# Hand-ordered drain steps for the last two trips on PE, ACT and DVE, with the final pair's second layer moved to another PSUM buffer

A Trainium2 kernel in raw Bass, reviewed for correctness before it was run.

## The reference

~~~python
import numpy as np
import jax
import jax.numpy as jnp
def _softmax(x, axis=-1):
    return jax.nn.softmax(x, axis=axis)
def _gelu(x):
    return jax.nn.gelu(x, approximate=True)
def _silu(x):
    return jax.nn.silu(x)
def _sigmoid(x):
    return jax.nn.sigmoid(x)
def _layernorm(x, axis=-1, eps=1e-05):
    m = jnp.mean(x, axis=axis, keepdims=True)
    v = jnp.var(x, axis=axis, keepdims=True)
    return (x - m) / jnp.sqrt(v + eps)
def _scatter_add(tgt, idx, src, axis=0):
    return tgt.at[idx].add(src)
def _segment_sum(src, seg, n):
    return jax.ops.segment_sum(src, seg, n)
kernel_name = 'mk_adj_resnorm_d2_adj_r2_b72ab8'
def setup_inputs(seed: int=0):
    np.random.seed(seed)
    _w = jnp.asarray
    def _rec_inputs():
        import jax
        import jax.numpy as jnp
        _gk = jax.random.key(seed)
        x = -0.0002928 + 1 * jax.random.normal(jax.random.fold_in(_gk, 1), (128, 128, 256), jnp.float32)
        _a = jax.random.bernoulli(jax.random.fold_in(_gk, 2), 0.0625, (128, 128, 128))
        _a = jnp.logical_or(_a, jnp.swapaxes(_a, -1, -2))
        _a = jnp.logical_or(_a, jnp.eye(128, dtype=bool))
        _af = _a.astype(jnp.float32)
        _af = _af * jax.random.uniform(jax.random.fold_in(_gk, 3), (128, 128, 128), jnp.float32, 0.05, 1)
        adj = _af
        return (x, adj)
    x, adj = _rec_inputs()
    def _L0_gnn_setup():
        import jax, jax.numpy as jnp
        import numpy as np
        B, N, DIN, DOUT, K = (4, 1024, 256, 256, 3)
        key = jax.random.key(seed)
        ks = jax.random.split(key, 8)
        X = jax.random.normal(ks[0], (B, N, DIN), dtype=jnp.float32)
        A = jax.random.uniform(ks[1], (B, N, N), dtype=jnp.float32)
        Wv = jax.random.normal(ks[2], (DIN, DOUT), dtype=jnp.float32) * 0.02
        bv = jax.random.normal(ks[3], (DOUT,), dtype=jnp.float32) * 0.02
        aw = jax.random.normal(ks[4], (2 * DOUT, 1), dtype=jnp.float32) * 0.05
        ab = jax.random.normal(ks[5], (1,), dtype=jnp.float32) * 0.05
        Wk = jax.random.normal(ks[6], (K, DIN, DOUT), dtype=jnp.float32) * 0.02
        bk = jax.random.normal(ks[7], (K, DOUT), dtype=jnp.float32) * 0.02
        return {'X': X, 'A': A, 'Wv': Wv, 'bv': bv, 'aw': aw, 'ab': ab, 'Wk': Wk, 'bk': bk}
    _L0_gnn_all = _L0_gnn_setup()
    _L0_gnn_in = {k: v for k, v in _L0_gnn_all.items() if k in ('Wv', 'bv', 'aw', 'ab', 'Wk', 'bk')}
    del _L0_gnn_all
    def _L1_gnn_setup():
        import jax, jax.numpy as jnp
        import numpy as np
        EPS = 1e-06
        key = jax.random.key(seed)
        k1, k2, k3 = jax.random.split(key, 3)
        B, N, F, O = (8, 2048, 256, 256)
        x = jax.random.normal(k1, (B, N, F), dtype=jnp.float32)
        adj = jax.random.uniform(k2, (B, N, N), dtype=jnp.float32)
        W = jax.random.normal(k3, (O, 2 * F), dtype=jnp.float32) * (1.0 / np.sqrt(2 * F))
        return {'x': x, 'adj': adj, 'W': W}
    _L1_gnn_all = _L1_gnn_setup()
    _L1_gnn_in = {k: v for k, v in _L1_gnn_all.items() if k in ('W',)}
    del _L1_gnn_all
    return {'x': x, 'adj': adj, 'L0_gnn_Wv': _L0_gnn_in['Wv'], 'L0_gnn_bv': _L0_gnn_in['bv'], 'L0_gnn_aw': _L0_gnn_in['aw'], 'L0_gnn_ab': _L0_gnn_in['ab'], 'L0_gnn_Wk': _L0_gnn_in['Wk'], 'L0_gnn_bk': _L0_gnn_in['bk'], 'L1_gnn_W': _L1_gnn_in['W']}
def reference(x, adj, L0_gnn_Wv, L0_gnn_bv, L0_gnn_aw, L0_gnn_ab, L0_gnn_Wk, L0_gnn_bk, L1_gnn_W):
    import jax
    import jax.numpy as jnp
    def _L0_gnn_ref(X, A, Wv, bv, aw, ab, Wk, bk):
        import jax, jax.numpy as jnp
        import numpy as np
        B, N, DIN, DOUT, K = (4, 1024, 256, 256, 3)
        d = Wv.shape[1]
        Xw = X @ Wv + bv
        sj = Xw @ aw[:d, 0]
        si = Xw @ aw[d:, 0]
        e = jax.nn.leaky_relu(sj[:, None, :] + si[:, :, None] + ab[0], negative_slope=0.2)
        alpha_matrix = A * jnp.exp(e)
        transition = alpha_matrix / (jnp.sum(alpha_matrix, axis=-1, keepdims=True) + 1e-12)
        H = jnp.zeros(X.shape[:-1] + (d,), dtype=X.dtype)
        Xk = X
        for k in range(Wk.shape[0]):
            H = H + Xk @ Wk[k] + bk[k]
            Xk = jnp.einsum('bij,bjd->bid', transition, Xk)
        return jax.nn.relu(H)
    def _L1_gnn_ref(x, adj, W):
        import jax, jax.numpy as jnp
        import numpy as np
        EPS = 1e-06
        deg = jnp.sum(adj, axis=-1, keepdims=True)
        agg = jnp.einsum('bij,bjf->bif', adj, x) / jnp.maximum(deg, EPS)
        cat = jnp.concatenate([x, agg], axis=2)
        out = jnp.einsum('bnf,of->bno', cat, W)
        return jax.nn.relu(out)
    x = _layernorm(x + _L0_gnn_ref(x, adj, L0_gnn_Wv, L0_gnn_bv, L0_gnn_aw, L0_gnn_ab, L0_gnn_Wk, L0_gnn_bk), axis=-1)
    x = _layernorm(x + _L1_gnn_ref(x, adj, L1_gnn_W), axis=-1)
    return x
_drawn_inputs = setup_inputs
def setup_inputs(seed=0):
    import zlib
    import numpy as np
    out = dict(_drawn_inputs(seed))
    spreads = {}
    factors = {'L0_gnn_Wv': 4.412, 'L0_gnn_bv': 23.531, 'L0_gnn_aw': 4.499}
    for name, (base, spread) in spreads.items():
        noise = np.random.default_rng([zlib.crc32(name.encode()), seed]).standard_normal(out[name].shape)
        drawn = base * np.exp(spread * noise) if base else spread * noise
        out[name] = jnp.asarray(drawn.astype(out[name].dtype))
    for name, factor in factors.items():
        out[name] = (out[name] * factor).astype(out[name].dtype)
    return out
~~~

## The kernel before

This version passed the check below.

~~~python
from contextlib import ExitStack
import concourse.bass as bass
from concourse import mybir
ALU = mybir.AluOpType
ACT = mybir.ActivationFunctionType
F32 = mybir.dt.float32
F32R = mybir.dt.float32r
P = 128
D = 256
C = D // P
GP = 2
LEAK = 0.2
LN_EPS = 1e-5
ROW_EPS = 1e-12
DEG_EPS = 1e-6
def wait_count(eng, sem, count):
    if not (isinstance(count, int) and count <= 0):
        eng.wait_ge(sem, count)
def graph_layers_kernel(nc, xt, adj, x, adjt, wk, wvt, awbv, ab, bk, w1, out):
    NP = xt.shape[0]
    LEAD, LAG = 3, 4
    WARM_UP = 12
    LOOP0 = 6
    LOOP1 = NP - LEAD - (NP - LEAD) % 2
    def there(r):
        return not isinstance(r, int) or 0 <= r < NP
    def at(p, n):
        return isinstance(p, int) and p == n
    def steps(eng, step):
        for p in range(-LEAD, LOOP0):
            step(p, p % 2)
        with eng.Fori(LOOP0, LOOP1, 2) as i:
            step(i, 0)
            step(i + 1, 1)
        for p in range(LOOP1, NP + LAG):
            step(p, p % 2)
    def dma_count(r, k):
        return (r - k) * 8 + 16
    with ExitStack() as ctx:
        def sb(name, shape, dt=F32):
            return ctx.enter_context(nc.sbuf_tensor(name, shape, dt))
        def psum(name, shape):
            return ctx.enter_context(nc.psum_tensor(name, shape, F32))
        def sem(name):
            return ctx.enter_context(nc.semaphore(name))
        def sem2(name):
            return [sem(f"{name}_0"), sem(f"{name}_1")]
        ps_m = psum("ps_m", [P, GP, 512])
        ps_z = psum("ps_z", [P, GP, 512])
        ps_q = psum("ps_q", [P, GP, 512])
        ps_x = psum("ps_x", [P, GP, C, P])
        ps_u = psum("ps_u", [P, 2, GP, P])
        ident = sb("ident", [P, P])
        ones = sb("ones", [P, P])
        half = sb("half", [P, GP])
        wk_raw = sb("wk_raw", [P, C, 3 * D])
        w1_raw = sb("w1_raw", [P, C, 2 * D])
        w01_hi = sb("w01_hi", [P, C, 2 * D], F32R)
        w01_lo = sb("w01_lo", [P, C, 2 * D], F32R)
        w2s_hi = sb("w2s_hi", [P, C, D + 2], F32R)
        w2s_lo = sb("w2s_lo", [P, C, D + 2], F32R)
        w1_hi = sb("w1_hi", [P, C, 2 * D], F32R)
        w1_lo = sb("w1_lo", [P, C, 2 * D], F32R)
        wvt_sb = sb("wvt_sb", [P, C, D])
        awbv_sb = sb("awbv_sb", [P, C, 3])
        ws = sb("ws", [P, C, 2])
        cprod = sb("cprod", [P, 4])
        chalf = sb("chalf", [P, 1])
        bk_raw = sb("bk_raw", [P, D])
        bias = sb("bias", [P, D])
        table_out = sb("table_out", [P, 1])
        xt_raw = sb("xt_raw", [P, 2, GP * C * P])
        adj_sb = sb("adj_sb", [P, 2, GP * P])
        x_sb = sb("x_sb", [P, 2, GP * D])
        adjt_raw = sb("adjt_raw", [P, 2, GP * P])
        xt_hi = sb("xt_hi", [P, 2, GP * C * P], F32R)
        xt_lo = sb("xt_lo", [P, 2, GP * C * P], F32R)
        xw2_hi = sb("xw2_hi", [P, 2, GP, D], F32R)
        xw2_lo = sb("xw2_lo", [P, 2, GP, D], F32R)
        score = sb("score", [P, GP, 2])
        e_sum = sb("e_sum", [P, GP, P])
        e_leaky = sb("e_leaky", [P, GP * P])
        e_exp = sb("e_exp", [P, GP, P])
        alpha = sb("alpha", [P, GP, P])
        rowsum = sb("rowsum", [P, GP])
        rowinv = sb("rowinv", [P, GP])
        trans = sb("trans", [P, GP, P])
        tt_hi = sb("tt_hi", [P, GP, P], F32R)
        tt_lo = sb("tt_lo", [P, GP, P], F32R)
        z_hi = sb("z_hi", [P, GP, D], F32R)
        z_lo = sb("z_lo", [P, GP, D], F32R)
        hb = sb("hb", [P, GP, D])
        y1 = sb("y1", [P, GP, D])
        bn6 = sb("bn6", [P, GP, 6])
        mv = sb("mv", [P, GP, 2])
        var1 = sb("var1", [P, GP])
        rstd1 = sb("rstd1", [P, GP])
        x1 = sb("x1", [P, 2, GP, D])
        x1t_hi = sb("x1t_hi", [P, GP, C, P], F32R)
        x1t_lo = sb("x1t_lo", [P, GP, C, P], F32R)
        adjt_hi = sb("adjt_hi", [P, 2, GP * P], F32R)
        adjt_lo = sb("adjt_lo", [P, 2, GP * P], F32R)
        self_sb = sb("self_sb", [P, GP, D])
        q_hi = sb("q_hi", [P, GP, D + 2], F32R)
        q_lo = sb("q_lo", [P, GP, D], F32R)
        deg = sb("deg", [P, GP])
        deginv = sb("deginv", [P, GP])
        o_sum = sb("o_sum", [P, GP, D])
        y2 = sb("y2", [P, 2, GP, D])
        sum2 = sb("sum2", [P, 2, GP])
        nmean2 = sb("nmean2", [P, 2, GP])
        sq_out = sb("sq_out", [P, GP, D])
        sq2 = sb("sq2", [P, 2, GP])
        var2 = sb("var2", [P, 2, GP])
        rstd2 = sb("rstd2", [P, 2, GP])
        shift2 = sb("shift2", [P, 2, GP])
        out_sb = sb("out_sb", [P, 2, GP, D])
        s_sw = sem("score_weights_loaded")
        s_w2_in, s_w01_in, s_w1_in = sem("w2_loaded"), sem("w01_loaded"), sem("w1_loaded")
        s_zero = sem("bias_rows_zeroed")
        s_bk = sem("bias_rows_loaded")
        s_fill = sem("ident_filled")
        s_id = sem("ident_ready")
        s_const = sem("consts_ready")
        s_ws = sem("score_weights_in_psum")
        s_ab = sem("ab_loaded")
        s_bsum, s_bias = sem("bias_sum_in_psum"), sem("bias_ready")
        s_cp = sem("score_const_products")
        s_cs = sem("score_const_in_psum")
        s_dset = sem("dve_setup_chain")
        s_w2s = sem("w2_and_score_weights_split")
        s_w01 = sem("w01_split")
        s_w1 = sem("w1_split")
        s_w01_hi, s_w1_hi = sem("w01_hi_ready"), sem("w1_hi_ready")
        s_chalf = sem("score_const_ready")
        xt_in, adj_in, x_in, adjt_in = sem2("xt_in"), sem2("adj_in"), sem2("x_in"), sem2("adjt_in")
        stored = sem2("out_stored")
        s_xt_hi, s_xt_lo, s_xt_used = sem("xt_hi_ready"), sem2("xt_lo_ready"), sem("xt_used")
        s_xw2 = sem2("xw2_in_psum")
        s_xw2_hi, s_xw2_lo = sem2("xw2_hi_ready"), sem2("xw2_lo_ready")
        s_score = sem("score_ready")
        s_u = sem("src_score_in_psum")
        s_esum, s_leaky, s_exp = sem("e_sum_ready"), sem("e_leaky_ready"), sem("e_exp_ready")
        s_alpha, s_rowinv, s_trans = sem("alpha_ready"), sem("rowinv_ready"), sem("trans_ready")
        s_tt, s_tt_hi, s_tt_lo = sem("tt_in_psum"), sem("tt_hi_ready"), sem("tt_lo_ready")
        s_z, s_z_hi, s_z_lo = sem2("z_in_psum"), sem2("z_hi_ready"), sem2("z_lo_ready")
        s_h = sem2("h_in_psum")
        s_hb, s_y1 = sem("hb_ready"), sem2("y1_ready")
        s_bn, s_mv, s_var1 = sem2("y1_stats"), sem2("mv_ready"), sem("var1_ready")
        s_rstd1 = sem("rstd1_ready")
        s_x1 = sem2("x1_ready")
        s_x1t, s_x1t_hi, s_x1t_lo = sem("x1t_in_psum"), sem2("x1t_hi_ready"), sem("x1t_lo_ready")
        s_adjt_hi, s_adjt_lo = sem("adjt_hi_ready"), sem("adjt_lo_ready")
        s_pq, s_q_hi, s_q_lo, s_self = sem2("x1w_in_psum"), sem2("q_hi_ready"), sem2("q_lo_ready"), sem2("self_ready")
        s_agg = sem2("agg_in_psum")
        s_deg, s_deginv = sem("deg_ready"), sem("deginv_ready")
        s_o = sem2("o_sum_ready")
        s_y2, s_nmean2, s_sq2, s_var2 = sem2("y2_ready"), sem("nmean2_ready"), sem2("sq2_ready"), sem("var2_ready")
        s_rstd2, s_shift2, s_out = sem("rstd2_ready"), sem("shift2_ready"), sem("out_ready")
        block = ctx.enter_context(nc.Block())
        @block.sync
        def _(sp):
            sp.dma_start(wk_raw[:, :, 2 * D:3 * D], wk[:, :, 2 * D:3 * D]).then_inc(s_w2_in, 16)
            def load_xt(r, k):
                wait_count(sp, s_xt_hi, r - 1)
                wait_count(sp, s_xt_lo[1], r - 1)
                sp.dma_start(xt_raw[:, k, :], xt[r]).then_inc(xt_in[k], 16)
            def load_adj(r, k):
                wait_count(sp, s_alpha, r - 1)
                sp.dma_start(adj_sb[:, k, :], adj[r]).then_inc(adj_in[k], 16)
            def load_x(r, k):
                wait_count(sp, s_y1[1], r - 1)
                sp.dma_start(x_sb[:, k, :], x[r]).then_inc(x_in[k], 16)
            def load_adjt(r, k):
                wait_count(sp, s_adjt_hi, r - 1)
                wait_count(sp, s_adjt_lo, r - 1)
                sp.dma_start(adjt_raw[:, k, :], adjt[r]).then_inc(adjt_in[k], 16)
            def store(r, k):
                sp.wait_ge(s_out, r + 1)
                sp.dma_start(out[r], out_sb[:, k, :, :].rearrange("p g d -> p (g d)")).then_inc(stored[k], 16)
            def step(p, k):
                if there(p - 4):
                    store(p - 4, k)
                if at(p, -1):
                    sp.dma_start(w1_raw[:], w1).then_inc(s_w1_in, 16)
                if there(p + 3):
                    load_xt(p + 3, 1 - k)
                if there(p + 2):
                    load_adj(p + 2, k)
                if there(p):
                    load_adjt(p, k)
                if there(p + 1):
                    load_x(p + 1, 1 - k)
            steps(sp, step)
            for k in range(2):
                sp.wait_ge(stored[k], 16 * ((NP + 1 - k) // 2))
        @block.tensor
        def _(pe):
            pe.wait_ge(s_const, 1)
            for _ in range(WARM_UP):
                nc.tensor.matmul(ps_u[:, 0, 0, :], ones[:, :], ones[:, :], start=True, stop=True)
            pe.wait_ge(s_sw, 32)
            for c in range(C):
                for k in range(C):
                    mm = nc.tensor.matmul(ps_m[:, 0, 2 * c:2 * c + 2], wvt_sb[:, k, c * P:(c + 1) * P],
                                          awbv_sb[:, k, 0:2], start=(k == 0), stop=(k == C - 1))
            mm.then_inc(s_ws, 1)
            pe.wait_ge(s_ab, 16)
            pe.wait_ge(s_cp, 1)
            nc.tensor.matmul(ps_z[:, 1, 0:3], ones[:, :], cprod[:, 0:3], start=True, stop=True).then_inc(s_cs, 1)
            pe.wait_ge(s_w2s, 1)
            pe.wait_ge(s_id, 1)
            def halves(acc, st_hi, st_lo, mv_hi, mv_lo, start, stop, wide=None):
                nc.tensor.matmul(acc(mv_hi), st_hi, mv_hi, start=start, stop=False, skip_group_check=True)
                nc.tensor.matmul(acc(mv_lo), st_hi, mv_lo, start=False, stop=False, skip_group_check=True)
                return nc.tensor.matmul(acc(mv_hi), st_lo, mv_hi, start=False, stop=stop, skip_group_check=True)
            def project2(r, k):
                pe.wait_ge(s_xt_hi, r + 1)
                for g in range(GP):
                    pe.wait_ge(s_xt_lo[g], r + 1)
                    wait_count(pe, s_xw2_lo[g], r)
                    for c in range(C):
                        cols = slice((g * C + c) * P, (g * C + c + 1) * P)
                        mm = halves(lambda m: ps_m[:, g, 0:m.shape[-1]], xt_hi[:, k, cols], xt_lo[:, k, cols],
                                    w2s_hi[:, c, :], w2s_lo[:, c, :], c == 0, c == C - 1)
                    mm.then_inc(s_xw2[g], 1)
            def project01(r, k, g):
                wait_count(pe, s_hb, r)
                for c in range(C):
                    cols = slice((g * C + c) * P, (g * C + c + 1) * P)
                    mm = halves(lambda m: ps_z[:, g, 0:m.shape[-1]], xt_hi[:, k, cols], xt_lo[:, k, cols],
                                w01_hi[:, c, :], w01_lo[:, c, :], c == 0, False)
                if g == GP - 1:
                    mm.then_inc(s_xt_used, 1)
            def spread_source(r):
                pe.wait_ge(s_score, r + 1)
                wait_count(pe, s_tt_lo, r)
                for g in range(GP):
                    mm = nc.tensor.transpose(ps_u[:, 0, g, :], score[:, g, 0:1].to_broadcast([P, P]), ident[:, :])
                mm.then_inc(s_u, 1)
            def transpose_t(r):
                pe.wait_ge(s_trans, r + 1)
                for g in range(GP):
                    mm = nc.tensor.transpose(ps_u[:, 1, g, :], trans[:, g, :], ident[:, :])
                mm.then_inc(s_tt, 1)
            def hop1(r, k):
                pe.wait_ge(s_tt_hi, r + 1)
                pe.wait_ge(s_tt_lo, r + 1)
                for g in range(GP):
                    pe.wait_ge(s_xw2_hi[g], r + 1)
                    pe.wait_ge(s_xw2_lo[g], r + 1)
                    halves(lambda m: ps_z[:, g, D:2 * D], tt_hi[:, g, :], tt_lo[:, g, :],
                           xw2_hi[:, k, g, :], xw2_lo[:, k, g, :], False, False).then_inc(s_z[g], 1)
            def hop2(r):
                for g in range(GP):
                    pe.wait_ge(s_z_hi[g], r + 1)
                    pe.wait_ge(s_z_lo[g], r + 1)
                    halves(lambda m: ps_z[:, g, 0:D], tt_hi[:, g, :], tt_lo[:, g, :],
                           z_hi[:, g, :], z_lo[:, g, :], False, True).then_inc(s_h[g], 1)
            def transpose_x1(r, k):
                wait_count(pe, s_x1t_lo, r)
                for g in range(GP):
                    pe.wait_ge(s_x1[g], r + 1)
                    for c in range(C):
                        mm = nc.tensor.transpose(ps_x[:, g, c, :], x1[:, k, g, c * P:(c + 1) * P], ident[:, :])
                mm.then_inc(s_x1t, 1)
            def project_x1(r, g):
                pe.wait_ge(s_x1t_hi[g], r + 1)
                wait_count(pe, s_o[g], r)
                for c in range(C):
                    nc.tensor.matmul(ps_q[:, g, :], x1t_hi[:, g, c, :], w1_hi[:, c, :], start=(c == 0),
                                     stop=False, skip_group_check=True)
                    nc.tensor.matmul(ps_q[:, g, :], x1t_hi[:, g, c, :], w1_lo[:, c, :], start=False,
                                     stop=False, skip_group_check=True)
                pe.wait_ge(s_x1t_lo, r + 1)
                for c in range(C):
                    mm = nc.tensor.matmul(ps_q[:, g, :], x1t_lo[:, g, c, :], w1_hi[:, c, :], start=False,
                                          stop=(c == C - 1), skip_group_check=True)
                mm.then_inc(s_pq[g], 1)
            def aggregate(r, k):
                pe.wait_ge(s_adjt_hi, r + 1)
                pe.wait_ge(s_adjt_lo, r + 1)
                for g in range(GP):
                    pe.wait_ge(s_self[g], r + 1)
                    pe.wait_ge(s_q_hi[g], r + 1)
                    pe.wait_ge(s_q_lo[g], r + 1)
                    cols = slice(g * P, (g + 1) * P)
                    halves(lambda m: ps_q[:, g, 0:m.shape[-1]], adjt_hi[:, k, cols], adjt_lo[:, k, cols],
                           q_hi[:, g, :], q_lo[:, g, :], True, True).then_inc(s_agg[g], 1)
            def step(p, k):
                if there(p + 1):
                    project2(p + 1, 1 - k)
                first = at(p, 0)
                if at(p, -1):
                    pe.wait_ge(s_bk, 16)
                    nc.tensor.matmul(ps_q[:, 0, 0:D], ones[:, :], bk_raw[:, :], start=True,
                                     stop=True).then_inc(s_bsum, 1)
                    spread_source(0)
                    pe.wait_ge(s_w01, 1)
                    project01(0, 0, 0)
                if first:
                    project01(0, 0, 1)
                elif there(p):
                    project01(p, k, 0)
                if there(p - 2) and not at(p, NP - 1):
                    aggregate(p - 2, k)
                if there(p):
                    transpose_t(p)
                    if not first:
                        project01(p, k, 1)
                if at(p, NP - 1):
                    aggregate(p - 2, k)
                if there(p - 1):
                    transpose_x1(p - 1, 1 - k)
                if there(p):
                    hop1(p, k)
                if there(p + 1) and not (at(p, -1)):
                    spread_source(p + 1)
                if at(p, 1):
                    pe.wait_ge(s_w1, 1)
                    pe.wait_ge(s_bias, 1)
                if there(p - 1):
                    project_x1(p - 1, 0)
                if there(p):
                    hop2(p)
                if there(p - 1):
                    project_x1(p - 1, 1)
            steps(pe, step)
        @block.scalar
        def _(act):
            def copy_score(r):
                act.wait_ge(s_xw2[0], r + 1)
                act.wait_ge(s_xw2[1], r + 1)
                wait_count(act, s_u, r)
                nc.scalar.activation(score[:, :, :], ps_m[:, :, D:D + 2], ACT.Identity,
                                     bias=chalf[:, 0:1]).then_inc(s_score, 1)
            def split_xw2(r, k, g):
                wait_count(act, s_z[g], r - 1)
                nc.scalar.activation(xw2_hi[:, k, g, :], ps_m[:, g, 0:D], ACT.Copy).then_inc(s_xw2_hi[g], 1)
            def split_tt(r):
                act.wait_ge(s_tt, r + 1)
                wait_count(act, s_h[1], r)
                nc.scalar.activation(tt_hi[:, :, :], ps_u[:, 1, :, :], ACT.Copy).then_inc(s_tt_hi, 1)
            def split_adjt(r, k):
                act.wait_ge(adjt_in[k], dma_count(r, k))
                wait_count(act, s_agg[1], r - 1)
                nc.scalar.activation(adjt_hi[:, k, :], adjt_raw[:, k, :], ACT.Copy).then_inc(s_adjt_hi, 1)
            def split_x1t(r):
                act.wait_ge(s_x1t, r + 1)
                wait_count(act, s_pq[1], r)
                for g in range(GP):
                    nc.scalar.activation(x1t_hi[:, g, :, :], ps_x[:, g, :, :], ACT.Copy).then_inc(s_x1t_hi[g], 1)
            def add_scores(r):
                act.wait_ge(s_u, r + 1)
                act.wait_ge(s_score, r + 1)
                wait_count(act, s_leaky, r)
                for g in range(GP):
                    a = nc.scalar.activation(e_sum[:, g, :], ps_u[:, 0, g, :], ACT.Identity,
                                             bias=score[:, g, 1:2])
                a.then_inc(s_esum, 1)
            def split_z(r, g):
                act.wait_ge(s_z[g], r + 1)
                wait_count(act, s_h[g], r)
                nc.scalar.activation(z_hi[:, g, :], ps_z[:, g, D:2 * D], ACT.Copy).then_inc(s_z_hi[g], 1)
            def square_y2(r, k):
                act.wait_ge(s_nmean2, r + 1)
                wait_count(act, s_var2, r - 1)
                for g in range(GP):
                    wait_count(act, s_sq2[g], r)
                    nc.scalar.activation(sq_out[:, g, :], y2[:, k, g, :], ACT.Square, bias=nmean2[:, k, g:g + 1],
                                         accum_out=sq2[:, k, g:g + 1]).then_inc(s_sq2[g], 1)
            def split_xt(r, k):
                act.wait_ge(xt_in[k], dma_count(r, k))
                wait_count(act, s_xt_used, r - 1)
                nc.scalar.activation(xt_hi[:, k, :], xt_raw[:, k, :], ACT.Copy).then_inc(s_xt_hi, 1)
            def exponential(r):
                act.wait_ge(s_leaky, r + 1)
                wait_count(act, s_alpha, r)
                nc.scalar.activation(e_exp[:, :, :], e_leaky[:, :].rearrange("p (g n) -> p g n", g=GP),
                                     ACT.Exp).then_inc(s_exp, 1)
            def split_q(r, g):
                act.wait_ge(s_pq[g], r + 1)
                wait_count(act, s_o[g], r)
                nc.scalar.activation(self_sb[:, g, :], ps_q[:, g, 0:D], ACT.Copy).then_inc(s_self[g], 1)
                wait_count(act, s_agg[g], r)
                nc.scalar.activation(q_hi[:, g, 0:D], ps_q[:, g, D:2 * D], ACT.Copy).then_inc(s_q_hi[g], 1)
            def scale_rows(r):
                act.wait_ge(s_rowinv, r + 1)
                wait_count(act, s_tt, r)
                for g in range(GP):
                    a = nc.scalar.activation(trans[:, g, :], alpha[:, g, :], ACT.Copy, scale=rowinv[:, g:g + 1])
                a.then_inc(s_trans, 1)
            act.dma_start(wvt_sb[:], wvt).then_inc(s_sw, 16)
            act.dma_start(awbv_sb[:], awbv).then_inc(s_sw, 16)
            act.dma_start(wk_raw[:, :, 0:2 * D], wk[:, :, 0:2 * D]).then_inc(s_w01_in, 16)
            act.wait_ge(s_const, 1)
            nc.scalar.activation(table_out[:, :], ones[:, 0:1], ACT.Exp)
            def step(p, k):
                filling = isinstance(p, int) and p < 0
                if filling and there(p + 2):
                    split_xt(p + 2, k)
                if filling and p == -1:
                    act.wait_ge(s_w01_in, 16)
                    nc.scalar.activation(w01_hi[:, :, :], wk_raw[:, :, 0:2 * D], ACT.Copy).then_inc(s_w01_hi, 1)
                    act.wait_ge(s_chalf, 1)
                if there(p - 2):
                    split_q(p - 2, 1)
                if there(p + 1):
                    copy_score(p + 1)
                    split_xw2(p + 1, 1 - k, 0)
                    split_xw2(p + 1, 1 - k, 1)
                if filling and p == -1:
                    act.wait_ge(s_w1_in, 16)
                    nc.scalar.activation(w1_hi[:, :, :], w1_raw[:, :, :], ACT.Copy).then_inc(s_w1_hi, 1)
                if there(p):
                    split_tt(p)
                if at(p, 0):
                    split_xt(2, 0)
                if there(p - 1):
                    split_adjt(p - 1, 1 - k)
                if there(p - 3):
                    square_y2(p - 3, 1 - k)
                if there(p - 1):
                    split_x1t(p - 1)
                if there(p):
                    split_z(p, 0)
                    split_z(p, 1)
                if there(p + 1):
                    add_scores(p + 1)
                if not (isinstance(p, int) and p <= 0) and there(p + 2):
                    split_xt(p + 2, k)
                if there(p + 1):
                    exponential(p + 1)
                if there(p - 1):
                    split_q(p - 1, 0)
                if there(p + 1):
                    scale_rows(p + 1)
            steps(act, step)
        @block.gpsimd
        def _(pool):
            nc.gpsimd.memset(cprod[:], 0.0).then_inc(s_zero, 1)
            nc.gpsimd.memset(bk_raw[:], 0.0).then_inc(s_zero, 1)
            pool.wait_ge(s_zero, 2)
            pool.dma_start(cprod[0:1, 2:3], ab).then_inc(s_ab, 16)
            pool.dma_start(bk_raw[0:3, :], bk).then_inc(s_bk, 16)
            nc.gpsimd.memset(ident[:], 0.0).then_inc(s_fill, 1)
            nc.gpsimd.memset(half[:], -0.5).then_inc(s_fill, 1)
            pool.wait_ge(s_fill, 2)
            nc.gpsimd.affine_select(out=ident[:], in_=ident[:], compare_op=ALU.not_equal, fill=1.0, base=0,
                                    pattern=[[-1, P]], channel_multiplier=1).then_inc(s_id, 1)
            def rstd_of_y1(r):
                pool.wait_ge(s_var1, r + 1)
                wait_count(pool, s_x1[1], r)
                nc.gpsimd.tensor_tensor(rstd1[:, :], var1[:, :], half[:, :], ALU.pow).then_inc(s_rstd1, 1)
            def split_adjt(r, k):
                pool.wait_ge(s_adjt_hi, r + 1)
                wait_count(pool, s_agg[1], r - 1)
                nc.gpsimd.tensor_tensor(adjt_lo[:, k, :], adjt_raw[:, k, :], adjt_hi[:, k, :].bitcast(F32),
                                        ALU.subtract).then_inc(s_adjt_lo, 1)
            def y2_scale_ready(r, k):
                wait_count(pool, stored[k], dma_count(r - 2, k))
                pool.wait_ge(s_shift2, r + 1)
            def normalise_y2(r, k):
                for g in range(GP):
                    t = nc.gpsimd.tensor_scalar(out_sb[:, k, g, :], y2[:, k, g, :], rstd2[:, k, g:g + 1],
                                                shift2[:, k, g:g + 1], ALU.mult, ALU.add)
                t.then_inc(s_out, 1)
            def split_xt(r, k):
                pool.wait_ge(s_xt_hi, r + 1)
                wait_count(pool, s_xt_used, r - 1)
                for g in range(GP):
                    cols = slice(g * C * P, (g + 1) * C * P)
                    nc.gpsimd.tensor_tensor(xt_lo[:, k, cols], xt_raw[:, k, cols], xt_hi[:, k, cols].bitcast(F32),
                                            ALU.subtract).then_inc(s_xt_lo[g], 1)
            def rstd_of_y2(r, k):
                pool.wait_ge(s_var2, r + 1)
                nc.gpsimd.tensor_tensor(rstd2[:, k, :], var2[:, k, :], half[:, :], ALU.pow).then_inc(s_rstd2, 1)
                pool.wait_ge(s_rstd2, r + 1)
                nc.gpsimd.tensor_tensor(shift2[:, k, :], rstd2[:, k, :], nmean2[:, k, :],
                                        ALU.mult).then_inc(s_shift2, 1)
            def step(p, k):
                if there(p - 1):
                    rstd_of_y1(p - 1)
                    split_adjt(p - 1, 1 - k)
                if there(p - 3):
                    rstd_of_y2(p - 3, 1 - k)
                    y2_scale_ready(p - 3, 1 - k)
                if there(p + 2):
                    split_xt(p + 2, k)
                if at(p, -1):
                    pool.wait_ge(s_w1_hi, 1)
                    nc.gpsimd.tensor_tensor(w1_lo[:, :, :], w1_raw[:, :, :], w1_hi[:, :, :].bitcast(F32),
                                            ALU.subtract).then_inc(s_w1, 1)
                if there(p - 3):
                    normalise_y2(p - 3, 1 - k)
            steps(pool, step)
        @block.vector
        def _(dve):
            links = [0]
            def link(ins):
                links[0] += 1
                ins.then_inc(s_dset, 1)
                dve.wait_ge(s_dset, links[0])
            nc.vector.memset(ones[:], 1.0).then_inc(s_const, 1)
            dve.wait_ge(s_const, 1)
            for g in range(GP):
                link(nc.vector.tensor_copy(q_hi[:, g, D:D + 2], ones[:, 0:2]))
            dve.wait_ge(s_sw, 32)
            dve.wait_ge(s_zero, 2)
            link(nc.vector.tensor_tensor(cprod[:, 0:C], awbv_sb[:, :, 0], awbv_sb[:, :, 1], ALU.add))
            nc.vector.tensor_tensor(cprod[:, 0:C], cprod[:, 0:C], awbv_sb[:, :, 2], ALU.mult).then_inc(s_cp, 1)
            dve.wait_ge(s_w2_in, 16)
            w2 = wk_raw[:, :, 2 * D:3 * D]
            link(nc.vector.tensor_copy(w2s_hi[:, :, 0:D], w2))
            nc.vector.tensor_tensor(w2s_lo[:, :, 0:D], w2, w2s_hi[:, :, 0:D].bitcast(F32), ALU.subtract)
            dve.wait_ge(s_ws, 1)
            link(nc.vector.tensor_copy(ws[:, :, :], ps_m[:, 0, 0:2 * C].rearrange("p (c s) -> p c s", c=C)))
            link(nc.vector.tensor_copy(w2s_hi[:, :, D:D + 2], ws[:, :, :]))
            nc.vector.tensor_tensor(w2s_lo[:, :, D:D + 2], ws[:, :, :],
                                    w2s_hi[:, :, D:D + 2].bitcast(F32), ALU.subtract).then_inc(s_w2s, 1)
            dve.wait_ge(s_cs, 1)
            link(nc.vector.reduce_sum(chalf[:, :], ps_z[:, 1, 0:3], axis=mybir.AxisListType.X))
            nc.vector.tensor_scalar(chalf[:, :], chalf[:, :], 0.5, None, ALU.mult).then_inc(s_chalf, 1)
            dve.wait_ge(s_w01_hi, 1)
            nc.vector.tensor_tensor(w01_lo[:, :, :], wk_raw[:, :, 0:2 * D], w01_hi[:, :, :].bitcast(F32),
                                    ALU.subtract).then_inc(s_w01, 1)
            def add_bias(r):
                dve.wait_ge(s_h[0], r + 1)
                dve.wait_ge(s_h[1], r + 1)
                nc.vector.tensor_tensor(hb[:, :, :], ps_z[:, :, 0:D],
                                        bias[:, :].unsqueeze(1).to_broadcast([P, GP, D]), ALU.add).then_inc(s_hb, 1)
            def residual1(r, k):
                dve.wait_ge(x_in[k], dma_count(r, k))
                dve.wait_ge(s_hb, r + 1)
                wait_count(dve, s_x1[1], r)
                for g in range(GP):
                    nc.vector.scalar_tensor_tensor(out=y1[:, g, :], in0=hb[:, g, :], scalar=0.0,
                                                   in1=x_sb[:, k, g * D:(g + 1) * D], op0=ALU.max,
                                                   op1=ALU.add).then_inc(s_y1[g], 1)
            def statistics1(r):
                for g in range(GP):
                    dve.wait_ge(s_y1[g], r + 1)
                    nc.vector.bn_stats(bn6[:, g, :], y1[:, g, :]).then_inc(s_bn[g], 1)
            def stats1_written(r):
                dve.wait_ge(s_bn[0], r + 1)
                dve.wait_ge(s_bn[1], r + 1)
            def moments1(r):
                for g in range(GP):
                    nc.vector.bn_aggr(mv[:, g, :], bn6[:, g, :]).then_inc(s_mv[g], 1)
                dve.wait_ge(s_mv[0], r + 1)
                dve.wait_ge(s_mv[1], r + 1)
                wait_count(dve, s_rstd1, r)
                nc.vector.tensor_scalar(var1[:, :], mv[:, :, 1], LN_EPS, None, ALU.add).then_inc(s_var1, 1)
            def split_xw2(r, k, g):
                dve.wait_ge(s_score, r + 1)
                dve.wait_ge(s_xw2_hi[g], r + 1)
                wait_count(dve, s_z[g], r - 1)
                nc.vector.tensor_tensor(xw2_lo[:, k, g, :], ps_m[:, g, 0:D], xw2_hi[:, k, g, :].bitcast(F32),
                                        ALU.subtract).then_inc(s_xw2_lo[g], 1)
            def split_tt(r):
                dve.wait_ge(s_tt_hi, r + 1)
                wait_count(dve, s_h[1], r)
                nc.vector.tensor_tensor(tt_lo[:, :, :], ps_u[:, 1, :, :], tt_hi[:, :, :].bitcast(F32),
                                        ALU.subtract).then_inc(s_tt_lo, 1)
            def normalise_y1(r, k):
                dve.wait_ge(s_rstd1, r + 1)
                wait_count(dve, s_x1t, r - 1)
                for g in range(GP):
                    nc.vector.tensor_scalar(x1[:, k, g, :], y1[:, g, :], mv[:, g, 0:1], rstd1[:, g:g + 1],
                                            ALU.subtract, ALU.mult).then_inc(s_x1[g], 1)
            def degree(r):
                dve.wait_ge(s_agg[0], r + 1)
                dve.wait_ge(s_agg[1], r + 1)
                nc.vector.tensor_scalar(deg[:, :], ps_q[:, :, D], DEG_EPS, None, ALU.max).then_inc(s_deg, 1)
            def degree_inverse(r):
                dve.wait_ge(s_deg, r + 1)
                nc.vector.reciprocal(deginv[:, :], deg[:, :]).then_inc(s_deginv, 1)
            def add_aggregate(r):
                dve.wait_ge(s_deginv, r + 1)
                for g in range(GP):
                    dve.wait_ge(s_self[g], r + 1)
                    nc.vector.scalar_tensor_tensor(out=o_sum[:, g, :], in0=ps_q[:, g, 0:D],
                                                   scalar=deginv[:, g:g + 1], in1=self_sb[:, g, :],
                                                   op0=ALU.mult, op1=ALU.add).then_inc(s_o[g], 1)
            def residual2(r, k):
                wait_count(dve, s_out, r - 1)
                wait_count(dve, s_sq2[1], r - 1)
                for g in range(GP):
                    dve.wait_ge(s_o[g], r + 1)
                    nc.vector.scalar_tensor_tensor(out=y2[:, k, g, :], in0=o_sum[:, g, :], scalar=0.0,
                                                   in1=x1[:, k, g, :], op0=ALU.max, op1=ALU.add,
                                                   accum_out=sum2[:, k, g:g + 1]).then_inc(s_y2[g], 1)
            def mean2(r, k):
                dve.wait_ge(s_y2[0], r + 1)
                dve.wait_ge(s_y2[1], r + 1)
                wait_count(dve, s_shift2, r - 1)
                nc.vector.tensor_scalar(nmean2[:, k, :], sum2[:, k, :], -1.0 / D, None,
                                        ALU.mult).then_inc(s_nmean2, 1)
            def split_x1t(r):
                dve.wait_ge(s_x1t_hi[0], r + 1)
                dve.wait_ge(s_x1t_hi[1], r + 1)
                wait_count(dve, s_pq[1], r)
                nc.vector.tensor_tensor(x1t_lo[:, :, :, :], ps_x[:, :, :, :], x1t_hi[:, :, :, :].bitcast(F32),
                                        ALU.subtract).then_inc(s_x1t_lo, 1)
            def leaky(r):
                dve.wait_ge(s_esum, r + 1)
                wait_count(dve, s_exp, r)
                e = e_sum[:, :, :].rearrange("p g n -> p (g n)")
                nc.vector.scalar_tensor_tensor(out=e_leaky[:, :], in0=e, scalar=LEAK, in1=e, op0=ALU.mult,
                                               op1=ALU.max).then_inc(s_leaky, 1)
            def split_z(r, g):
                dve.wait_ge(s_z_hi[g], r + 1)
                wait_count(dve, s_h[g], r)
                nc.vector.tensor_tensor(z_lo[:, g, :], ps_z[:, g, D:2 * D], z_hi[:, g, :].bitcast(F32),
                                        ALU.subtract).then_inc(s_z_lo[g], 1)
            def weigh(r, k):
                dve.wait_ge(adj_in[k], dma_count(r, k))
                dve.wait_ge(s_exp, r + 1)
                wait_count(dve, s_trans, r)
                for g in range(GP):
                    a = nc.vector.tensor_tensor_reduce(alpha[:, g, :], adj_sb[:, k, g * P:(g + 1) * P],
                                                       e_exp[:, g, :], 1.0, ROW_EPS, ALU.mult, ALU.add,
                                                       rowsum[:, g:g + 1])
                a.then_inc(s_alpha, 1)
                dve.wait_ge(s_alpha, r + 1)
                nc.vector.reciprocal(rowinv[:, :], rowsum[:, :]).then_inc(s_rowinv, 1)
            def variance2(r, k):
                dve.wait_ge(s_sq2[0], r + 1)
                dve.wait_ge(s_sq2[1], r + 1)
                wait_count(dve, s_rstd2, r - 1)
                nc.vector.tensor_scalar(var2[:, k, :], sq2[:, k, :], 1.0 / D, LN_EPS, ALU.mult,
                                        ALU.add).then_inc(s_var2, 1)
            def split_q(r, g):
                dve.wait_ge(s_q_hi[g], r + 1)
                wait_count(dve, s_agg[g], r)
                nc.vector.tensor_tensor(q_lo[:, g, :], ps_q[:, g, D:2 * D], q_hi[:, g, 0:D].bitcast(F32),
                                        ALU.subtract).then_inc(s_q_lo[g], 1)
            def step(p, k):
                if there(p - 1):
                    statistics1(p - 1)
                    stats1_written(p - 1)
                if there(p - 2) and not at(p, NP):
                    split_q(p - 2, 1)
                if there(p - 1):
                    moments1(p - 1)
                if at(p, NP):
                    split_q(p - 2, 0)
                    split_q(p - 2, 1)
                if there(p + 1):
                    split_xw2(p + 1, 1 - k, 0)
                    split_xw2(p + 1, 1 - k, 1)
                if there(p - 1):
                    normalise_y1(p - 1, 1 - k)
                if there(p - 2):
                    degree(p - 2)
                if there(p):
                    split_tt(p)
                if there(p - 2):
                    degree_inverse(p - 2)
                if there(p - 2):
                    add_aggregate(p - 2)
                if there(p - 1):
                    split_x1t(p - 1)
                if there(p - 3):
                    variance2(p - 3, 1 - k)
                if there(p):
                    split_z(p, 0)
                    split_z(p, 1)
                if there(p + 1):
                    leaky(p + 1)
                if there(p - 2):
                    residual2(p - 2, k)
                if at(p, -1):
                    dve.wait_ge(s_bsum, 1)
                    nc.vector.tensor_copy(bias[:, :], ps_q[:, 0, 0:D]).then_inc(s_bias, 1)
                if there(p):
                    if at(p, 0):
                        dve.wait_ge(s_bias, 1)
                    add_bias(p)
                if there(p - 2):
                    mean2(p - 2, k)
                if there(p + 1):
                    weigh(p + 1, 1 - k)
                if there(p):
                    residual1(p, k)
                if there(p - 1) and not at(p, NP - 1):
                    split_q(p - 1, 0)
            steps(dve, step)
def kernel(x, adj, L0_gnn_Wv, L0_gnn_bv, L0_gnn_aw, L0_gnn_ab, L0_gnn_Wk, L0_gnn_bk, L1_gnn_W):
    import numpy as np
    import concourse.bacc as bacc
    from concourse.bass_utils import run_bass_kernel_spmd
    x, adj = np.asarray(x), np.asarray(adj)
    Wv, bv, aw, ab = (np.asarray(a) for a in (L0_gnn_Wv, L0_gnn_bv, L0_gnn_aw, L0_gnn_ab))
    Wk, bk, W1 = np.asarray(L0_gnn_Wk), np.asarray(L0_gnn_bk), np.asarray(L1_gnn_W)
    B = x.shape[0]
    NP = B // GP
    def rows(a):
        return a.reshape(C, P, -1).transpose(1, 0, 2)
    arrays = {
        "in_xt": x.reshape(NP, GP, P, C, P).transpose(0, 4, 1, 3, 2).reshape(NP, P, GP * C * P),
        "in_adj": adj.reshape(NP, GP, P, P).transpose(0, 2, 1, 3).reshape(NP, P, GP * P),
        "in_x": x.reshape(NP, GP, P, D).transpose(0, 2, 1, 3).reshape(NP, P, GP * D),
        "in_adjt": adj.reshape(NP, GP, P, P).transpose(0, 3, 1, 2).reshape(NP, P, GP * P),
        "in_wk": rows(Wk.transpose(1, 0, 2).reshape(D, 3 * D)),
        "in_wvt": rows(Wv.T),
        "in_awbv": rows(np.concatenate([aw.reshape(2, D), bv.reshape(1, D)]).T),
        "in_ab": ab.reshape(1, 1),
        "in_bk": bk,
        "in_w1": rows(W1.reshape(D, 2, D).transpose(2, 1, 0).reshape(D, 2 * D)),
    }
    arrays = {n: np.ascontiguousarray(a) for n, a in arrays.items()}
    nc = bacc.Bacc("TRN2", target_bir_lowering=False, num_devices=1)
    args = [nc.dram_tensor(n, a.shape, mybir.dt.from_np(a.dtype), kind="ExternalInput").ap()
            for n, a in arrays.items()]
    args.append(nc.dram_tensor("out_y", (NP, P, GP * D), F32, kind="ExternalOutput").ap())
    graph_layers_kernel(nc, *args)
    got = run_bass_kernel_spmd(nc, [arrays], core_ids=[0]).results[0]["out_y"]
    return got.reshape(NP, P, GP, D).transpose(0, 2, 1, 3).reshape(B, P, D)
~~~

## The change

The pipeline's tail is latency-bound, so the change gives tensor, scalar and vector engines a hand-written `last` order for steps `NP - 1` and `NP` in place of the generic `step`. The last pair's second-layer projection and aggregate go to `ps_m`, which is idle by then, so they need not wait for the previous pair to leave `ps_q`. Statistics of the last `y1` are computed one step earlier, and one `square_y2` and some `split_q` calls move to match. The results should be unchanged and only the drain shorter.

~~~diff
--- before.py
+++ after.py
@@ -25,16 +25,16 @@
     def there(r):
         return not isinstance(r, int) or 0 <= r < NP
     def at(p, n):
         return isinstance(p, int) and p == n
-    def steps(eng, step):
+    def steps(eng, step, last):
         for p in range(-LEAD, LOOP0):
             step(p, p % 2)
         with eng.Fori(LOOP0, LOOP1, 2) as i:
             step(i, 0)
             step(i + 1, 1)
         for p in range(LOOP1, NP + LAG):
-            step(p, p % 2)
+            (last if p in (NP - 1, NP) else step)(p, p % 2)
     def dma_count(r, k):
         return (r - k) * 8 + 16
     with ExitStack() as ctx:
         def sb(name, shape, dt=F32):
@@ -49,8 +49,10 @@
         ps_z = psum("ps_z", [P, GP, 512])
         ps_q = psum("ps_q", [P, GP, 512])
         ps_x = psum("ps_x", [P, GP, C, P])
         ps_u = psum("ps_u", [P, 2, GP, P])
+        def bank2(r):
+            return ps_m if at(r, NP - 1) else ps_q
         ident = sb("ident", [P, P])
         ones = sb("ones", [P, P])
         half = sb("half", [P, GP])
         wk_raw = sb("wk_raw", [P, C, 3 * D])
@@ -190,9 +192,9 @@
                 if there(p):
                     load_adjt(p, k)
                 if there(p + 1):
                     load_x(p + 1, 1 - k)
-            steps(sp, step)
+            steps(sp, step, step)
             for k in range(2):
                 sp.wait_ge(stored[k], 16 * ((NP + 1 - k) // 2))
         @block.tensor
         def _(pe):
@@ -265,17 +267,21 @@
                         mm = nc.tensor.transpose(ps_x[:, g, c, :], x1[:, k, g, c * P:(c + 1) * P], ident[:, :])
                 mm.then_inc(s_x1t, 1)
             def project_x1(r, g):
                 pe.wait_ge(s_x1t_hi[g], r + 1)
-                wait_count(pe, s_o[g], r)
+                if at(r, NP - 1):
+                    pe.wait_ge(s_xw2_lo[g], NP)
+                    pe.wait_ge(s_score, NP)
+                else:
+                    wait_count(pe, s_o[g], r)
                 for c in range(C):
-                    nc.tensor.matmul(ps_q[:, g, :], x1t_hi[:, g, c, :], w1_hi[:, c, :], start=(c == 0),
+                    nc.tensor.matmul(bank2(r)[:, g, :], x1t_hi[:, g, c, :], w1_hi[:, c, :], start=(c == 0),
                                      stop=False, skip_group_check=True)
-                    nc.tensor.matmul(ps_q[:, g, :], x1t_hi[:, g, c, :], w1_lo[:, c, :], start=False,
+                    nc.tensor.matmul(bank2(r)[:, g, :], x1t_hi[:, g, c, :], w1_lo[:, c, :], start=False,
                                      stop=False, skip_group_check=True)
                 pe.wait_ge(s_x1t_lo, r + 1)
                 for c in range(C):
-                    mm = nc.tensor.matmul(ps_q[:, g, :], x1t_lo[:, g, c, :], w1_hi[:, c, :], start=False,
+                    mm = nc.tensor.matmul(bank2(r)[:, g, :], x1t_lo[:, g, c, :], w1_hi[:, c, :], start=False,
                                           stop=(c == C - 1), skip_group_check=True)
                 mm.then_inc(s_pq[g], 1)
             def aggregate(r, k):
                 pe.wait_ge(s_adjt_hi, r + 1)
@@ -284,9 +290,9 @@
                     pe.wait_ge(s_self[g], r + 1)
                     pe.wait_ge(s_q_hi[g], r + 1)
                     pe.wait_ge(s_q_lo[g], r + 1)
                     cols = slice(g * P, (g + 1) * P)
-                    halves(lambda m: ps_q[:, g, 0:m.shape[-1]], adjt_hi[:, k, cols], adjt_lo[:, k, cols],
+                    halves(lambda m: bank2(r)[:, g, 0:m.shape[-1]], adjt_hi[:, k, cols], adjt_lo[:, k, cols],
                            q_hi[:, g, :], q_lo[:, g, :], True, True).then_inc(s_agg[g], 1)
             def step(p, k):
                 if there(p + 1):
                     project2(p + 1, 1 - k)
@@ -301,16 +307,14 @@
                 if first:
                     project01(0, 0, 1)
                 elif there(p):
                     project01(p, k, 0)
-                if there(p - 2) and not at(p, NP - 1):
+                if there(p - 2):
                     aggregate(p - 2, k)
                 if there(p):
                     transpose_t(p)
                     if not first:
                         project01(p, k, 1)
-                if at(p, NP - 1):
-                    aggregate(p - 2, k)
                 if there(p - 1):
                     transpose_x1(p - 1, 1 - k)
                 if there(p):
                     hop1(p, k)
@@ -324,9 +328,25 @@
                 if there(p):
                     hop2(p)
                 if there(p - 1):
                     project_x1(p - 1, 1)
-            steps(pe, step)
+            def last(p, k):
+                if p == NP - 1:
+                    project01(p, k, 0)
+                    transpose_t(p)
+                    project01(p, k, 1)
+                    hop1(p, k)
+                    aggregate(p - 2, k)
+                    hop2(p)
+                    transpose_x1(p - 1, 1 - k)
+                    project_x1(p - 1, 0)
+                    project_x1(p - 1, 1)
+                else:
+                    transpose_x1(p - 1, 1 - k)
+                    aggregate(p - 2, k)
+                    project_x1(p - 1, 0)
+                    project_x1(p - 1, 1)
+            steps(pe, step, last)
         @block.scalar
         def _(act):
             def copy_score(r):
                 act.wait_ge(s_xw2[0], r + 1)
@@ -380,11 +400,11 @@
                                      ACT.Exp).then_inc(s_exp, 1)
             def split_q(r, g):
                 act.wait_ge(s_pq[g], r + 1)
                 wait_count(act, s_o[g], r)
-                nc.scalar.activation(self_sb[:, g, :], ps_q[:, g, 0:D], ACT.Copy).then_inc(s_self[g], 1)
+                nc.scalar.activation(self_sb[:, g, :], bank2(r)[:, g, 0:D], ACT.Copy).then_inc(s_self[g], 1)
                 wait_count(act, s_agg[g], r)
-                nc.scalar.activation(q_hi[:, g, 0:D], ps_q[:, g, D:2 * D], ACT.Copy).then_inc(s_q_hi[g], 1)
+                nc.scalar.activation(q_hi[:, g, 0:D], bank2(r)[:, g, D:2 * D], ACT.Copy).then_inc(s_q_hi[g], 1)
             def scale_rows(r):
                 act.wait_ge(s_rowinv, r + 1)
                 wait_count(act, s_tt, r)
                 for g in range(GP):
@@ -432,11 +452,28 @@
                 if there(p + 1):
                     exponential(p + 1)
                 if there(p - 1):
                     split_q(p - 1, 0)
+                if at(p, NP - 2):
+                    square_y2(p - 2, k)
                 if there(p + 1):
                     scale_rows(p + 1)
-            steps(act, step)
+            def last(p, k):
+                if p == NP - 1:
+                    split_tt(p)
+                    split_q(p - 2, 1)
+                    split_z(p, 0)
+                    split_z(p, 1)
+                    split_adjt(p - 1, 1 - k)
+                    split_x1t(p - 1)
+                    split_q(p - 1, 0)
+                else:
+                    split_q(p - 2, 1)
+                    split_x1t(p - 1)
+                    split_adjt(p - 1, 1 - k)
+                    square_y2(p - 3, 1 - k)
+                    split_q(p - 1, 0)
+            steps(act, step, last)
         @block.gpsimd
         def _(pool):
             nc.gpsimd.memset(cprod[:], 0.0).then_inc(s_zero, 1)
             nc.gpsimd.memset(bk_raw[:], 0.0).then_inc(s_zero, 1)
@@ -492,9 +529,9 @@
                     nc.gpsimd.tensor_tensor(w1_lo[:, :, :], w1_raw[:, :, :], w1_hi[:, :, :].bitcast(F32),
                                             ALU.subtract).then_inc(s_w1, 1)
                 if there(p - 3):
                     normalise_y2(p - 3, 1 - k)
-            steps(pool, step)
+            steps(pool, step, step)
         @block.vector
         def _(dve):
             links = [0]
             def link(ins):
@@ -570,17 +607,17 @@
                                             ALU.subtract, ALU.mult).then_inc(s_x1[g], 1)
             def degree(r):
                 dve.wait_ge(s_agg[0], r + 1)
                 dve.wait_ge(s_agg[1], r + 1)
-                nc.vector.tensor_scalar(deg[:, :], ps_q[:, :, D], DEG_EPS, None, ALU.max).then_inc(s_deg, 1)
+                nc.vector.tensor_scalar(deg[:, :], bank2(r)[:, :, D], DEG_EPS, None, ALU.max).then_inc(s_deg, 1)
             def degree_inverse(r):
                 dve.wait_ge(s_deg, r + 1)
                 nc.vector.reciprocal(deginv[:, :], deg[:, :]).then_inc(s_deginv, 1)
             def add_aggregate(r):
                 dve.wait_ge(s_deginv, r + 1)
                 for g in range(GP):
                     dve.wait_ge(s_self[g], r + 1)
-                    nc.vector.scalar_tensor_tensor(out=o_sum[:, g, :], in0=ps_q[:, g, 0:D],
+                    nc.vector.scalar_tensor_tensor(out=o_sum[:, g, :], in0=bank2(r)[:, g, 0:D],
                                                    scalar=deginv[:, g:g + 1], in1=self_sb[:, g, :],
                                                    op0=ALU.mult, op1=ALU.add).then_inc(s_o[g], 1)
             def residual2(r, k):
                 wait_count(dve, s_out, r - 1)
@@ -632,21 +669,18 @@
                                         ALU.add).then_inc(s_var2, 1)
             def split_q(r, g):
                 dve.wait_ge(s_q_hi[g], r + 1)
                 wait_count(dve, s_agg[g], r)
-                nc.vector.tensor_tensor(q_lo[:, g, :], ps_q[:, g, D:2 * D], q_hi[:, g, 0:D].bitcast(F32),
+                nc.vector.tensor_tensor(q_lo[:, g, :], bank2(r)[:, g, D:2 * D], q_hi[:, g, 0:D].bitcast(F32),
                                         ALU.subtract).then_inc(s_q_lo[g], 1)
             def step(p, k):
                 if there(p - 1):
                     statistics1(p - 1)
                     stats1_written(p - 1)
-                if there(p - 2) and not at(p, NP):
+                if there(p - 2):
                     split_q(p - 2, 1)
                 if there(p - 1):
                     moments1(p - 1)
-                if at(p, NP):
-                    split_q(p - 2, 0)
-                    split_q(p - 2, 1)
                 if there(p + 1):
                     split_xw2(p + 1, 1 - k, 0)
                     split_xw2(p + 1, 1 - k, 1)
                 if there(p - 1):
@@ -682,11 +716,44 @@
                 if there(p + 1):
                     weigh(p + 1, 1 - k)
                 if there(p):
                     residual1(p, k)
-                if there(p - 1) and not at(p, NP - 1):
+                if there(p - 1) and not at(p, NP - 2):
                     split_q(p - 1, 0)
-            steps(dve, step)
+            def last(p, k):
+                if p == NP - 1:
+                    statistics1(p - 1)
+                    split_tt(p)
+                    moments1(p - 1)
+                    split_q(p - 2, 0)
+                    split_q(p - 2, 1)
+                    variance2(p - 3, 1 - k)
+                    split_z(p, 0)
+                    split_z(p, 1)
+                    normalise_y1(p - 1, 1 - k)
+                    degree(p - 2)
+                    degree_inverse(p - 2)
+                    add_aggregate(p - 2)
+                    add_bias(p)
+                    split_x1t(p - 1)
+                    residual1(p, k)
+                    statistics1(p)
+                    residual2(p - 2, k)
+                    moments1(p)
+                    mean2(p - 2, k)
+                else:
+                    split_q(p - 2, 0)
+                    normalise_y1(p - 1, 1 - k)
+                    split_q(p - 2, 1)
+                    split_x1t(p - 1)
+                    degree(p - 2)
+                    degree_inverse(p - 2)
+                    add_aggregate(p - 2)
+                    variance2(p - 3, 1 - k)
+                    residual2(p - 2, k)
+                    mean2(p - 2, k)
+                    split_q(p - 1, 0)
+            steps(dve, step, last)
 def kernel(x, adj, L0_gnn_Wv, L0_gnn_bv, L0_gnn_aw, L0_gnn_ab, L0_gnn_Wk, L0_gnn_bk, L1_gnn_W):
     import numpy as np
     import concourse.bacc as bacc
     from concourse.bass_utils import run_bass_kernel_spmd
~~~

## The check

The check is the build for the chip, then a run in the instruction-level simulator with its race detector on. The run must end, and the outputs must be finite and agree with the reference within bounds. The ways it can end:

A. it passes
B. a data race: two accesses to the same memory (SBUF, PSUM or DRAM) that nothing orders, a PSUM bank conflict among them
C. a semaphore race: a wait that different increments can meet, or an increment or clear that is not ordered with a wait and can change what the wait sees
D. deadlock or hang: instructions wait on each other for ever, whether the build finds the cycle, the simulator stops, or the run times out
E. NaN or inf turns up in an output or on the way
F. wrong values: finite, but they differ from the reference by more than the check allows
G. a read of memory that was never written or still holds another tile's data, or an access out of bounds
H. the build refuses the kernel: no space, an operand or instruction that the hardware rules do not allow, or a check of the builder such as low-precision accumulation
I. the chip stops the program with an error

## The review, before the run

NP = 64, so the loop covers p = 6..59, the tail is 60..67, and `last` replaces `step` at p = 63 and 64. SP and Pool keep `step`.

**Lowest trust: `bn6` in the vector engine's `last`.** In `step`, `statistics1(p - 1)` is followed by `stats1_written(p - 1)`, which holds the only waits on `s_bn`. `moments1` starts directly with `nc.vector.bn_aggr(mv[:, g, :], bn6[:, g, :])`; its own waits come later and concern `s_mv` and `s_rstd1`.

At p = 63 the new order is `statistics1(p - 1)`, `split_tt(p)`, `moments1(p - 1)`, and later `statistics1(p)`, `residual2(p - 2, k)`, `moments1(p)`. Neither place calls `stats1_written`.

No other wait closes the gap:
- `split_tt(63)` waits for `s_tt_hi` ≥ 64 and `s_h[1]` ≥ 63. The first goes back through `transpose_t(63)`, `scale_rows(63)` and `weigh(63)`, the second to `hop2(62)`. None of these depends on `bn_stats` of pair 62.
- `residual2(61)` waits for `s_out` ≥ 60, `s_sq2[1]` ≥ 60 and `s_o[g]` ≥ 62. None of them follows `bn_stats` of pair 63.

So `bn_aggr` reads `bn6` with only program order behind its writer. The Trainium skill's VectorE page says that the drain between DVE instructions does not make a same-engine read-after-write safe. It also reports that one intervening DVE op removed the stale read when measured, and both places have one. That is a timing observation, not a semaphore edge.

The rest of the kernel waits on same-engine hazards even across many instructions. `residual1` waits on `s_hb`, `degree_inverse` on `s_deg`, and ACT waits on `s_sq2[g]` merely to rewrite the scratch `sq_out`. A detector strict enough to need those waits should report this read. In the simulator the values would probably still be right.

**`ps_m` reuse, safe.** `project_x1(63, g)` waits for `s_xw2_lo[g]` ≥ 64 and `s_score` ≥ 64, which cover the DVE low split, the ACT high split before it, and `copy_score`. The first matmul has `start=(c == 0)`. Every consumer (`split_q` on ACT and DVE, `aggregate`, `degree`, `add_aggregate`) uses `bank2(r)`. In the loop `r` is not an int, so `ps_q` is chosen.

**`ps_q`, safe.** `project_x1(62, g)` waits for `s_o[g]` ≥ 62, after `degree(61)` and `add_aggregate(61, g)`. `aggregate(61)` and `aggregate(62)` wait for self, high and low.

**`self_sb` and `q_hi`, safe.** ACT keeps its `s_o[g]` and `s_agg[g]` waits for pair 63.

**Counts, safe.** `split_q(61, 0)` is skipped on DVE at p = 62 and done at 63. `(62, 0)` and `(62, 1)` come at 64, `(63, 0)` at the end of 64, `(63, 1)` at 65. `square_y2` runs 60 at p = 62, then 61, 62, 63 at p = 64, 65, 66. Each happens once, in order.

**Deadlock, none found.**
- `square_y2(60)` at p = 62 needs `mean2(60)`, which DVE runs before `weigh(63)`, so `scale_rows(63)` still gets its input.
- PE at 63 runs `hop1(63)`, `aggregate(61)`, `hop2(63)`, `transpose_x1(62)`. DVE supplies `tt_lo(63)`, `q_lo(61)`, `z_lo(63)` and `x1(62)` in that order, and ACT's order agrees.
- At 64, `normalise_y1(63)` needs Pool's `rstd_of_y1(63)`. Pool's previous step needs, among others, `adjt_hi` of 62, `var2` of 60 and store 58, all available.
- `stored` arithmetic: `dma_count(58, 0)` = 480 = 30 stores × 16.

**Other reused buffers, safe.** `x1` slot 1 is rewritten at 64 after `mean2(61)` has waited for `s_y2`. `y1` is rewritten for pair 63 after `s_x1[1]` ≥ 63, which also covers `mv`. `bn6` itself is rewritten only after `s_mv` ≥ 63.

**Numerics, shapes, build.** Matmul shapes, dtypes and splits are unchanged; a [128, 512] fp32 output still fills one bank.

Chances: A 16%, B 77%, C 1%, D 2%, E 1%, F 1%, G 1%, H 0.5%, I 0.5%.

Forecast: B

## The result

The version failed with a data race.

~~~text
RaceCondition: Single-core race (core 0)
READ(bn6) without proper synchronization with prior op WRITE(bn6) which is DVE instruction #2010, but this READ is only synchronized with DVE instructions through #2009.
Prior Instruction I-3321 : DVE BNStats wait:S[y1_ready_0]>=63 out=[dt.float32@bn6_set:[[12, 128], [1, 6]]] in=[dt.float32@y1_set:[[512, 128], [1, 256]]]  update:S[y1_stats_0]++1
Current Instruction I-3327 : DVE BNStatsAggregate out=[dt.float32@mv_set:[[4, 128], [1, 2]]] in=[dt.float32@bn6_set:[[12, 128], [1, 6]]]  update:S[mv_ready_0]++1
~~~

## The repair

A later version passed the same check. Against the failing version:

~~~diff
--- before.py
+++ after.py
@@ -722,6 +722,7 @@
             def last(p, k):
                 if p == NP - 1:
                     statistics1(p - 1)
+                    stats1_written(p - 1)
                     split_tt(p)
                     moments1(p - 1)
                     split_q(p - 2, 0)
@@ -737,6 +738,7 @@
                     split_x1t(p - 1)
                     residual1(p, k)
                     statistics1(p)
+                    stats1_written(p)
                     residual2(p - 2, k)
                     moments1(p)
                     mean2(p - 2, k)
~~~

## Which parts matter

Each of these was run through the same check:

- only the part of the repair at lines 725 to 725 (from `split_tt(p)`) of the failing version: failed with a data race, as before
- only the part of the repair at lines 740 to 740 (from `residual2(p - 2, k)`) of the failing version: failed with a data race, as before

## Why

**The fault.** `moments1` reads `bn6` in its first instruction, `nc.vector.bn_aggr(mv[:, g, :], bn6[:, g, :])`, with no wait in front of it. The waits inside `moments1`, on `s_mv` and `s_rstd1`, come after both `bn_aggr` instructions.

The edge from `bn_stats` to `bn_aggr` lives in a separate helper, `stats1_written`, which waits for `s_bn[0]` and `s_bn[1]`. The generic `step` calls it right after `statistics1(p - 1)`. The vector engine's `last` calls `statistics1` twice and `moments1` twice at p = `NP - 1` = 63, and never calls `stats1_written`.

**How the message arises.** The prior instruction waits for `S[y1_ready_0]>=63`. `statistics1(r)` waits for `r + 1`, so r = 62. That is `statistics1(p - 1)` at p = 63, the first instruction group of `last`.

The order on the vector engine is then:

1. `residual1(62)` ends the step p = 62, because `split_q(p - 1, 0)` is skipped there by `not at(p, NP - 2)`.
2. `bn_stats` for g = 0 runs, then `bn_stats` for g = 1.
3. `split_tt(63)` runs.
4. `bn_aggr` for g = 0 reads `bn6`.

The `bn_stats` for g = 1 waits for `s_y1[1]` ≥ 63, which the last instruction of `residual1(62)` raises. That matches the tool's limit: the reader is ordered behind #2009, and the writer is the next instruction, #2010. Matching #2009 to that instruction is a reading of the code order; the message does not name it.

The waits of `split_tt(63)` add nothing. `s_tt_hi` ≥ 64 and `s_h[1]` ≥ 63 go back to work that does not depend on `bn_stats` of pair 62. The increment `y1_stats_0` was raised, but no instruction before the read waited for it.

**The second place.** Later in the same trip `statistics1(p)`, `residual2(p - 2, k)` and `moments1(p)` repeat the pattern for pair 63. `residual2(61)` waits for `s_out`, `s_sq2[1]` and `s_o[g]`, none of which follows `bn_stats` of pair 63.

**The repair.** It adds `stats1_written(p - 1)` before `split_tt(p)` and `stats1_written(p)` before `residual2(p - 2, k)`. The first waits for `s_bn` ≥ 63, the second for `s_bn` ≥ 64. `s_bn[g]` rises by one per pair, and its producers stand just before the waits on the same engine, so both values are reached.

This cures the fault. The increment is attached to the `bn_stats` instruction that writes the data, so the wait is a true edge from producer to reader.

Both lines are needed: each one alone still failed with a data race. No other line of the repair exists.

**Not settled.** The messages of the two partial runs are not printed. That the run with only the first line stops at pair 63 is inferred from the code. No run shows whether any value in the failing version came out wrong.

## On a chip

Harm is possible but not shown. The Trainium skill's VectorE page says that program order and the drain do not make a same-engine read-after-write safe, yet it measured that one intervening DVE instruction removed the stale read, and here at least two stand between each `bn_stats` and the `bn_aggr` that reads its result. `bn_stats` followed by `bn_aggr` is not among the cases that page measured, so the ordering would rest on timing alone.

## The review in hindsight

The review forecast B and named the buffer, the missing helper and both places. The deciding step was the comparison of `last` with `step`: "`stats1_written(p - 1)`, which holds the only waits on `s_bn`", followed by "Neither place calls `stats1_written`."

It then tested whether another wait in between closed the gap, by tracing `split_tt(63)` and `residual2(61)` back to their producers. The tool's limit of #2009 agrees with the trace of `split_tt(63)`; the message does not concern `residual2(61)`.

The remaining doubt was whether the detector accepts program order on one engine. The review answered it from the kernel itself, since `residual1` waits on `s_hb` and ACT waits on `s_sq2[g]` for same-engine hazards. The run confirmed it. No real flaw stands out.

## What to carry to other kernels

When a generic step is rewritten by hand for some trips, list every call of the old step, including helpers that only wait and issue no instruction, and account for each one in the new order. A consumer whose wait stands in a separate helper can lose its edge, with its own code unchanged, when the call of that helper is left out. In raw Bass, do not count program order as the edge for a same-engine read-after-write on DVE: look for a semaphore wait before the reader that can be met only after the producer has completed, or for an explicit drain between the two. The instructions placed in between did not satisfy the race detector here. Check each copy of the pattern: here repairing either place alone still failed.
